# A change to a kernel

A Trainium2 kernel in raw Bass. Each change is traced through the code before it is run; then its result is given, and at the end why.

## The inputs

From the reference program:

~~~python
kernel_name = 'mk_vit_tower_postln_d1_tok_img1024_r4_00a3bc'
~~~

The reference program's inputs, by name, type and shape:

~~~text
x: float32 [64, 3, 96, 96]
L0_tok_W: float32 [256, 768]
L0_tok_b: float32 [256]
L0_tok_cls_token: float32 [1, 1, 256]
L0_tok_pos_embed: float32 [1, 37, 256]
L0_attn_Wq: float32 [256, 1024]
L0_attn_Wkv: float32 [256, 2048]
L0_attn_Wout: float32 [1024, 256]
L0_attn_b_out: float32 [256]
L0_attn_pos_emb: float32 [64, 64]
L0_ffn_router_w: float32 [256, 8]
L0_ffn_gate_w: float32 [8, 256, 256]
L0_ffn_up_w: float32 [8, 256, 256]
L0_ffn_down_w: float32 [8, 256, 256]
L0_ffn_shared_gate_w: float32 [256, 512]
L0_ffn_shared_up_w: float32 [256, 512]
L0_ffn_shared_down_w: float32 [512, 256]
~~~

## The kernel

This version passes the check below. Parts that the changes do not touch are left out, as marked.

~~~python
from contextlib import ExitStack
import concourse.bass as bass
from concourse import mybir
ALU = mybir.AluOpType
ACT = mybir.ActivationFunctionType
F32 = mybir.dt.float32
I16 = mybir.dt.int16
I32 = mybir.dt.int32
U32 = mybir.dt.uint32
AX_X = mybir.AxisListType.X
def vit_tower(nc, x, tok_w, tok_b, cls_token, pos_embed, wq, wkv, wout, b_out, cope_emb,
              router_w, gate_w, up_w, down_w, sh_gate_w, sh_up_w, sh_down_w, out):
    P = 128
    IMGS, CH, SIDE, _ = x.shape
    EMB, PD = tok_w.shape
# ... lines 16 to 18 left out
    KE = EMB // P
# ... lines 20 to 24 left out
    NEXP, _, FF = gate_w.shape
    SH = sh_gate_w.shape[1] // FF
    TOPK = 2
    TPG = 3
    ROWS = TPG * TOK
    G = -(-IMGS // TPG)
# ... lines 31 to 35 left out
    SCALE = float(DH) ** -0.5
    RNE = 12582912.0
    EPS = 1e-5
    SHIFTS = [32, 16, 8, 4, 2]
    REC = EMB + TOPK
    TOKENS = G * ROWS
    CAP = -(-G * ROWS // P) * P
    NT = (TOPK * G * ROWS - NEXP) // P + NEXP
    SLOTS = NEXP * CAP + NT * P
    assert NT % 4 == 2 and NEXP == 8 and SLOTS % P == 0 and G % 4 == 2
    assert TOK + 1 < 64 and FF == 256 and EMB == 256 and ROWS <= P
    with ExitStack() as ctx:
        def sb(name, shape, dt=F32):
            return ctx.enter_context(nc.sbuf_tensor(name, shape, dt))
        def sem(name):
            return ctx.enter_context(nc.semaphore(name))
        tokT = sb("tokT", [P, KP, EMB])
        wq_sb = sb("wq_sb", [P, KE, INNER])
        wkv_sb = sb("wkv_sb", [P, KE, 2 * INNER])
        wout_sb = sb("wout_sb", [P, FT, EMB])
        gu_sb = sb("gu_sb", [P, NEXP, KE, 2, FF])
        down_sb = sb("down_sb", [P, NEXP, KE, EMB])
        sgu_sb = sb("sgu_sb", [P, SH, KE, 2, FF])
        sdown_sb = sb("sdown_sb", [P, SH * KE, EMB])
        rw_sb = sb("rw_sb", [P, KE, NEXP])
        bout_b = sb("bout_b", [P, EMB])
        pe_nat = sb("pe_nat", [TOK + 2, EMB])
# ... lines 63 to 70 left out
        iota8 = sb("iota8", [P, NEXP])
# ... lines 72 to 76 left out
        htok = sb("htok", [P, EMB])
# ... lines 78 to 102 left out
        res1 = sb("res1", [P, EMB])
        h1 = sb("h1", [P, EMB])
# ... lines 105 to 110 left out
        rlg = sb("rlg", [P, NEXP])
        rexp = sb("rexp", [P, NEXP])
        rsum = sb("rsum", [P, 1])
        rinv = sb("rinv", [P, 1])
        rsc = sb("rsc", [P, NEXP])
        top = sb("top", [P, 8])
        topi = sb("topi", [P, 8], U32)
        topf = sb("topf", [P, 8])
        c1 = sb("c1", [P, NEXP])
        c2 = sb("c2", [P, NEXP])
        chosen = sb("chosen", [P, NEXP])
        earlier = sb("earlier", [P, NEXP])
        slot8 = sb("slot8", [P, NEXP])
        pick = sb("pick", [P, TOPK, NEXP])
        slotf = sb("slotf", [P, TOPK])
        idf = sb("idf", [P, 1])
        ids = sb("ids", [P, TOPK], U32)
        rec = sb("rec", [P, REC])
        slotu = sb("slotu", [P, TOPK], U32)
# ... lines 130 to 134 left out
        ones = sb("ones", [P, P])
        slot0 = sb("slot0", [P, NEXP])
        no_ids = sb("no_ids", [P, SLOTS // P], U32)
        tile_no = sb("tile_no", [P, NT])
        past = sb("past", [P, NT, NEXP])
        cnt = sb("cnt", [P, 3, NEXP])
        tl = sb("tl", [P, 3, NT])
        AT_ONCE = 6
        names = sb("names", [P, NT // 4])
        tile_experts = sb("tile_experts", [P, NT // 4], I32)
        tile_slot = sb("tile_slot", [P, NT], I32)
# ... lines 146 to 150 left out
        y_sb = spare[:, 4 * P:4 * P + 2 * EMB].rearrange("p (i e) -> p i e", i=2)
        xg = attn[:].rearrange("p h b j -> p (h b j)")[:, :4 * EMB].rearrange("p (b e) -> p b e", b=4)
        NB = 4
        last_a = wkv_sb[:].rearrange("p k n -> p (k n)")
        yc = last_a[:, :2 * NB * EMB].rearrange("p (b j e) -> p b j e", b=NB, j=TOPK)
        resc = last_a[:, 2 * NB * EMB:3 * NB * EMB].rearrange("p (b e) -> p b e", b=NB)
        outc = last_a[:, 3 * NB * EMB:].rearrange("p (b e) -> p b e", b=NB)
# ... lines 158 to 162 left out
        h1_d = nc.dram_tensor("h1_d", [TOPK * TOKENS, EMB], F32, kind="Internal").ap()
        rec_d = nc.dram_tensor("rec_d", [TOKENS, REC], F32, kind="Internal").ap()
        ids_d = nc.dram_tensor("ids_d", [SLOTS, 1], U32, kind="Internal").ap()
        y_d = nc.dram_tensor("y_d", [TOPK * TOKENS, EMB], F32, kind="Internal").ap()
# ... lines 167 to 169 left out
        ps_s = ctx.enter_context(nc.psum_tensor("ps_s", [P, 512], F32))
        ps_acc = ctx.enter_context(nc.psum_tensor("ps_acc", [P, 512], F32))
# ... lines 172 to 175 left out
        w_ffn = sem("w_ffn")
# ... lines 177 to 208 left out
        proj_done = sem("proj_done")
        res1_done = sem("res1_done")
        var1 = sem("var1")
        rstd1 = sem("rstd1")
        h1_ready = sem("h1_ready")
        h1t_done = sem("h1t_done")
        h1t_sb = sem("h1t_sb")
        rout_done = sem("rout_done")
        rlg_ready = sem("rlg_ready")
        rexp_ready = sem("rexp_ready")
        gu_done = sem("gu_done")
        thg_ready = sem("thg_ready")
        hid_ready = sem("hid_ready")
        hidt_done = sem("hidt_done")
        hidt_sb = sem("hidt_sb")
        ffn_done = sem("ffn_done")
# ... lines 225 to 230 stand in the diff
        ids_stored = sem("ids_stored")
        ids_left = sem("ids_left")
        ids_zeroed = sem("ids_zeroed")
        counted = sem("counted")
        tiles_ready = sem("tiles_ready")
        ids_taken = sem("ids_taken")
        ids_kept = sem("ids_kept")
        xg_zeroed = sem("xg_zeroed")
        tile_ids = [sem(f"tile_ids_{i}") for i in range(4)]
        tile_x = [sem(f"tile_x_{i}") for i in range(4)]
        tile_xt = sem("tile_xt")
        tile_xt_sb = sem("tile_xt_sb")
        tile_gu = sem("tile_gu")
        tile_tanh = sem("tile_tanh")
        tile_hid = sem("tile_hid")
        tile_hidt = sem("tile_hidt")
        tile_hidt_sb = sem("tile_hidt_sb")
        tile_y = sem("tile_y")
        tile_y_sb = sem("tile_y_sb")
        tile_stored = [sem(f"tile_stored_{i}") for i in range(4)]
        rec_in = [sem(f"rec_in_{i}") for i in range(NB)]
        res2_done = sem("res2_done")
        var2 = sem("var2")
        rstd2 = sem("rstd2")
        out_ready = sem("out_ready")
        stored = [sem(f"stored_{i}") for i in range(NB)]
        dve_tab = sem("dve_tab")
        dve_tile = sem("dve_tile")
        dve_last = sem("dve_last")
        dve_attn = sem("dve_attn")
        dve_soft = sem("dve_soft")
# ... lines 262 to 268 stand in the diff
            return isinstance(g, int) and g == 0
        x_rows = x.rearrange("b c (r i) w -> (b c r) (i w)", i=PATCH)
        out_rows = out.rearrange("b t e -> (b t) e")
        def split(t, a0, a1):
            return t[:ROWS, :, a0:a1].rearrange("p (k h) a -> p k h a", h=4)
        def halves(t, a0, a1):
            return t[:ROWS, :, a0:a1].rearrange("p (k h) a -> p k h a", h=HB)
        def apart(eng):
            eng.nop(nofuse=True)
        block = ctx.enter_context(nc.Block())
        @block.sync
        def _(sp):
            def load_x(g, row):
                if not first(g):
                    sp.wait_ge(xp_ready, g)
                sp.dma_start(x_sb[:, :], x_rows[bass.ds(row, XR), :]).then_inc(x_in, 16)
            def store_rows(g, row):
# ... lines 286 to 291 stand in the diff
            load_x(0, 0)
            sp.dma_start(pe_nat[:TOK, :], pos_embed[0]).then_inc(w_small, 16)
            sp.dma_start(pe_nat[TOK:TOK + 1, :], tok_b.rearrange("(a e) -> a e", a=1)).then_inc(w_small, 16)
            sp.dma_start(pe_nat[TOK + 1:, :], cls_token[0]).then_inc(w_small, 16)
            for h in range(2):
                sp.dma_start(cope_nat[DH * h:DH * h + DH, :], cope_emb).then_inc(w_small, 16)
            sp.dma_start(wq_sb[:, :, :], wq.rearrange("(t p) n -> p t n", p=P)).then_inc(w_q, 16)
            sp.dma_start(wkv_sb[:, :, :], wkv.rearrange("(t p) n -> p t n", p=P)).then_inc(w_kv, 16)
            sp.dma_start(wout_sb[:, :, :], wout.rearrange("(t p) n -> p t n", p=P)).then_inc(w_o, 16)
            load_x(1, XR)
            sp.dma_start(bout_b[:, :], b_out.partition_broadcast(P)).then_inc(w_o, 16)
            sp.dma_start(rw_sb[:, :, :], router_w.rearrange("(t p) e -> p t e", p=P)).then_inc(w_ffn, 16)
            for t in range(KE):
                rows = slice(P * t, P * t + P)
                for j, w in enumerate((sh_gate_w, sh_up_w)):
                    sp.dma_start(sgu_sb[:, :, t, j, :], w[rows, :].rearrange("p (s f) -> p s f", f=FF)
                                 ).then_inc(w_ffn, 16)
                for j, w in enumerate((gate_w, up_w)):
                    sp.dma_start(gu_sb[:, :, t, j, :], w[:, rows, :].rearrange("e p f -> p e f")
                                 ).then_inc(w_ffn, 16)
                sp.dma_start(down_sb[:, :, t, :], down_w[:, rows, :].rearrange("e p n -> p e n")
                             ).then_inc(w_ffn, 16)
            sp.dma_start(sdown_sb[:, :, :], sh_down_w.rearrange("(t p) n -> p t n", p=P)).then_inc(w_ffn, 16)
            sp.wait_ge(consts, N_CONSTS)
            sp.dma_start(ids_d.rearrange("(p n) o -> p (n o)", p=P), no_ids[:, :]).then_inc(ids_zeroed, 16)
# ... lines 317 to 325 stand in the diff
            sp.wait_ge(tiles_ready, 1)
# ... lines 327 to 332 stand in the diff
                    sp.wait_ge(ids_taken, t + 1)
                    load_ids(t + 4, b)
            for t in range(NT - 6, NT - 4):
                sp.wait_ge(ids_taken, t + 1)
                load_ids(t + 4, t % 4)
            by_token = y_d.rearrange("(j n) e -> n j e", j=TOPK)
            def load_rec(g, row, b):
                sp.dma_start(recc[:ROWS, b], rec_d[bass.ds(row, ROWS), :]).then_inc(rec_in[b], 16)
                sp.dma_start(yc[:ROWS, b], by_token[bass.ds(row, ROWS)]).then_inc(rec_in[b], 16)
            sp.wait_ge(rec_stored, 16 * G + 1)
            for b in range(4):
                sp.wait_ge(tile_stored[b], 16 * -(-(NT - b) // 4))
            for g in range(NB):
                load_rec(g, g * ROWS, g)
            with sp.Fori(1, G // NB) as four:
                for b in range(NB):
# ... lines 349 to 355 left out
            sp.wait_ge(h1_stored, 16 * TOPK * G)
        N_W_FFN = 16 * (2 + 5 * KE)
        @block.gpsimd
        def _(pool):
# ... lines 360 to 365 left out
            nc.gpsimd.iota(iota8[:], pattern=[[1, NEXP]], base=0, channel_multiplier=0,
                           allow_small_or_imprecise_dtypes=True).then_inc(consts, 1)
            nc.gpsimd.memset(ones[:], 1.0).then_inc(consts, 1)
            nc.gpsimd.memset(earlier_than[:], 1.0).then_inc(consts, 1)
            nc.gpsimd.memset(earlier[:], 0.0).then_inc(consts, 1)
            nc.gpsimd.memset(no_ids[:], TOPK * TOKENS).then_inc(consts, 1)
            for table, pattern, row in ((slot0, [[CAP, NEXP]], 0), (tile_no, [[1, NT]], 0), (idf, [[0, 1]], 1)):
                nc.gpsimd.iota(table[:], pattern=pattern, base=0, channel_multiplier=row,
# ... lines 374 to 377 left out
            nc.gpsimd.affine_select(out=same_img[:], in_=same_img[:], compare_op=ALU.is_ge, fill=0.0, base=0,
# ... lines 379 to 383 left out
            nc.gpsimd.affine_select(out=same_img[:], in_=same_img[:], compare_op=ALU.is_ge, fill=0.0,
                                    base=TOK - 1, pattern=[[TOK, TPG], [0, TOK]],
                                    channel_multiplier=-1).then_inc(consts, 1)
            def regroup(g):
                pool.wait_ge(x_in, g * 16 + 16)
                if not first(g):
                    pool.wait_ge(xt_done, g * 2)
                apart(pool)
                nc.gpsimd.tensor_copy(xp_sb[:, :, :].rearrange("p r (i w) -> p r i w", w=PATCH),
                                      x_sb[:, :].rearrange("p (i r w) -> p r i w", r=NPH, w=PATCH)
                                      ).then_inc(xp_ready, 1)
            def stage1(g):
                pool.wait_ge(ht_sb, g + 1)
                if first(g):
                    pool.wait_ge(w_o, 32)
                nc.gpsimd.tensor_tensor(htok[:ROWS], htok[:ROWS], bout_b[:ROWS], ALU.add).then_inc(htok_ready, 1)
            def norm(g, var, ve, rs, rstd):
# ... lines 401 to 407 stand in the diff
                        ids_d[:, :], bass.IndirectOffsetOnAxis(ap=slotu[:ROWS, j:j + 1], axis=0),
                        ids[:ROWS, j:j + 1], None).then_inc(ids_stored, 16)
            def numbers_left(f):
                if not first(f):
                    pool.wait_ge(ids_stored, f * 16 * TOPK)
                apart(pool)
                pool.nop().then_inc(ids_left, 1)
            regroup(0)
            regroup(1)
            stage1(0)
            pool.wait_ge(ids_zeroed, 16)
            def middle(t):
                if not isinstance(t, int) or t < G - 1:
                    regroup(t + 1)
                norm(t - 1, var1, ve1, rs1, rstd1)
                stage1(t)
# ... lines 424 to 432 left out
            LAST_ID = TOPK * TOKENS - 1
# ... lines 434 to 455 left out
            pool.wait_ge(h1_stored, 16 * TOPK * G)
# ... lines 457 to 469 left out
            with pool.Fori(1, NT // 4 - 1) as four:
# ... lines 471 to 473 left out
            for t in range(NT - 6, NT):
                if t + 2 < NT:
                    keep_ids(t + 2, (t + 2) // 4, (t + 2) % 4)
                scatter_y(t, t % 4)
            def norm_last(pair):
                pool.wait_ge(var2, pair + 1)
                of = bass.ds(pair * 2, 2)
                nc.gpsimd.tensor_tensor(rsc2[:ROWS, of], vec[:ROWS, of], neg_half[:ROWS].to_broadcast([ROWS, 2]),
# ... lines 482 to 485 left out
        def _(pe):
            def patches(g):
                if not first(g):
                    pe.wait_ge(v_ready, g * 2 - 1)
                if not isinstance(g, int) or g > 1:
# ... lines 491 to 493 left out
                for half, bank in enumerate([ps_s, ps_acc]):
# ... lines 495 to 531 left out
            def v_part(g, s):
                if s == 0 and not first(g):
                    pe.wait_ge(sum_read, g)
# ... lines 535 to 557 left out
            def attend(g, ahead):
# ... lines 559 to 574 left out
                            mm = nc.tensor.matmul(ps_e[odd * DH:odd * DH + DH, half,
                                                       f % 4 * ROWS:(f % 4 + 1) * ROWS],
                                                  v_sb[:ROWS, h * DH:h * DH + DH], attnT[:ROWS, h],
                                                  start=True, stop=True)
                    mm.then_inc(o_done, 1)
                if first(g):
                    pe.wait_ge(w_o, 32)
                for f in range(FT):
                    if f % 4 == 0:
                        pe.wait_ge(ot_sb, g * 2 + f // 4 + 1)
                    mm = nc.tensor.matmul(ps_s[:ROWS, :EMB], oT[:, f], wout_sb[:, f, :],
                                          start=(f == 0), stop=(f == FT - 1))
                mm.then_inc(proj_done, 1)
            def ffn(f, after, ahead):
                pe.wait_ge(v_ready, after * 2 + 2)
                pe.wait_ge(h1t_sb, f + 1)
                for k in range(KE):
# ... lines 592 to 597 stand in the diff
                        mm = nc.tensor.matmul(ps_g[:ROWS, (i + 1) % 2], h1T[:, k], sgu_sb[:, i, k],
                                              start=(k == 0), stop=(k == KE - 1))
# ... lines 600 to 605 stand in the diff
                    pe.wait_ge(hid_ready, f * NFF + i + 1)
                    for k in range(KE):
                        mm = nc.tensor.transpose([ps_t[:, 0], ps_s][i][:, k * ROWS:(k + 1) * ROWS],
                                                 hid[:ROWS, i % 2, k * P:(k + 1) * P], ident[:ROWS, :ROWS])
                    mm.then_inc(hidt_done, 1)
                    if ahead is not None and i == NFF - 1:
                        qk(ahead, 1)
                for i in range(NFF):
                    pe.wait_ge(hidt_sb, f * NFF + i + 1)
                    if i == 0:
                        pe.wait_ge(sum_read, f + 1)
                    for k in range(KE):
                        mm = nc.tensor.matmul(ps_acc[:ROWS, :EMB], hidT[:, i % 2, k, :ROWS], sdown_sb[:, i * KE + k],
                                              start=(i == 0 and k == 0), stop=(i == NFF - 1 and k == KE - 1))
                mm.then_inc(ffn_done, 1)
# ... lines 621 to 626 stand in the diff
                nc.tensor.matmul(ps_s[:ROWS, EMB:EMB + NEXP], ones[:ROWS, :ROWS], earlier[:ROWS],
                                 start=False, stop=True).then_inc(rank_done, 1)
            pe.wait_ge(w_tok, 16)
            pe.wait_ge(consts, N_CONSTS)
            for s, bank in enumerate([ps_g[:, 0], ps_g[:, 1], ps_t[:, 0]]):
                for j in range(2):
                    for m in range(KE):
                        mm = nc.tensor.transpose(bank[:, j * EMB + m * P:j * EMB + m * P + P],
                                                 w_nat[:, m, (2 * s + j) * P:(2 * s + j + 1) * P], ident[:])
                mm.then_inc(setup_t, 1)
            pe.wait_ge(w_small, 80)
            for m in range(KE):
                mm = nc.tensor.transpose(ps_t[:, 1, m * (TOK + 2):(m + 1) * (TOK + 2)],
                                         pe_nat[:, m * P:(m + 1) * P], ident[:TOK + 2, :TOK + 2])
            mm.then_inc(setup_t, 1)
            pe.wait_ge(setup_sb, 3)
            pe.wait_ge(tables, 8)
            pe.wait_ge(zeroed, 3)
            def before(t, ahead):
                score(t)
                v_part(t, 0)
                if not first(t):
                    attend(t - 1, t)
                cope_tables(t)
                if ahead is not None:
                    patches(ahead)
                if first(t):
                    pe.wait_ge(sim_sb, 2)
                v_part(t, 1)
                h_by_tokens(t)
                if not first(t):
                    normed(t - 1)
                if ahead is not None:
                    embed(ahead)
            patches(0)
            embed(0)
# ... lines 663 to 672 stand in the diff
            ffn(G - 3, G - 2, G - 1)
            before(G - 1, None)
            ffn(G - 2, G - 1, None)
# ... lines 676 to 684 stand in the diff
                for k in range(KE):
                    mm = nc.tensor.transpose(x_banks[b % 2][:, k * P:(k + 1) * P], xg[:, b, k * P:(k + 1) * P],
                                             ident[:])
                mm.then_inc(tile_xt, 1)
            def experts(four):
                named = nc.tensor.value_load(tile_experts[0:1, bass.ds(four, 1)], min_val=0,
                                             max_val=NEXP ** AT_ONCE - 1)
                of = []
                for n in range(AT_ONCE):
                    of.append(nc.tensor.snap(named >> (3 * n) & (NEXP - 1)))
                return of
            def gate_up_tile(t, i, e):
                pe.wait_ge(tile_xt_sb, t + 1)
                for k in range(KE):
                    mm = nc.tensor.matmul(ps_g[:, i], xgT[:, i, k],
                                          gu_sb[:, bass.ds(e, 1), k].rearrange("p o j f -> p (o j f)"),
                                          start=(k == 0), stop=(k == KE - 1))
                mm.then_inc(tile_gu, 1)
            def tile(turn, b, ahead, e, e_ahead):
                t, i = turn * 4 + b, b % 2
                pe.wait_ge(tile_hid, t + 1)
                for k in range(KE):
                    mm = nc.tensor.transpose(ps_t[:, i, k * P:(k + 1) * P], hid[:, i, k * P:(k + 1) * P], ident[:])
                mm.then_inc(tile_hidt, 1)
                if ahead >= 3:
                    transpose_x(t + 3, turn + (b + 3) // 4, (b + 3) % 4)
                if ahead >= 2:
                    gate_up_tile(t + 2, i, e_ahead)
                pe.wait_ge(tile_hidt_sb, t + 1)
                for k in range(KE):
                    mm = nc.tensor.matmul(ps_e[:, i, :EMB], hidT[:, i, k],
                                          down_sb[:, bass.ds(e, 1), k].rearrange("p o f -> p (o f)"),
                                          start=(k == 0), stop=(k == KE - 1))
# ... lines 718 to 723 stand in the diff
            transpose_x(2, 0, 2)
            gate_up_tile(1, 1, of[1])
            with pe.Fori(0, NT // 4 - 1) as four:
                of = experts(four)
                for b in range(4):
                    tile(four, b, 3, of[b], of[b + 2])
            of = experts(NT // 4 - 1) + [None, None]
            for n in range(6):
                t = NT - 6 + n
                tile(t // 4, t % 4, min(3, NT - 1 - t), of[n], of[n + 2])
        @block.scalar
        def _(act):
            def embed(g):
                for half, bank in enumerate([ps_s, ps_acc]):
                    act.wait_ge(xt_done, g * 2 + half + 1)
                    nc.scalar.copy(patT[:, half], bank[:, :NPH * XR].rearrange("p (c n) -> p c n", n=XR)
                                   ).then_inc(xt_sb, 1)
# ... lines 741 to 766 left out
            def h_by_tokens(g):
# ... lines 768 to 770 left out
                nc.scalar.copy(htok[:ROWS], ps_t[:ROWS, 1, :EMB]).then_inc(ht_sb, 1)
# ... lines 772 to 783 left out
            def spread(g):
                act.wait_ge(weights, g + 1)
                nc.scalar.copy(attn[:ROWS], lg[:ROWS].unsqueeze(2).to_broadcast([ROWS, HEADS, TPG, TOK])
                               ).then_inc(attn_ready, 1)
            def ffn(f, ahead):
# ... lines 789 to 799 left out
                for i in range(NFF):
                    act.wait_ge(hidt_done, f * NFF + i + 1)
                    nc.scalar.copy(hidT[:, i % 2, :, :ROWS],
                                   [ps_t[:, 0], ps_s][i][:, :KE * ROWS].rearrange("p (k r) -> p k r", k=KE)
# ... lines 804 to 846 left out
            x_banks = [ps_s, ps_acc]
            def x_in_sbuf(t, i):
                act.wait_ge(tile_xt, t + 1)
                nc.scalar.copy(xgT[:, i], x_banks[i][:, :EMB].rearrange("p (k r) -> p k r", k=KE)
# ... lines 851 to 854 left out
            def tile(t, i, ahead):
                act.wait_ge(tile_hidt, t + 1)
                nc.scalar.copy(hidT[:, i], ps_t[:, i, :EMB].rearrange("p (k r) -> p k r", k=KE)
# ... lines 858 to 868 left out
            with act.Fori(0, NT // 2 - 2) as pair:
                for i in range(2):
                    tile(pair * 2 + i, i, 3)
            for t in range(NT - 4, NT):
                tile(t, t % 2, min(3, NT - 1 - t))
            def store(g, row, b, lo):
                act.wait_ge(out_ready, g + 1)
                n = (ROWS - lo) // 16 * 16
                act.dma_start(out_rows[bass.ds(row, n), :], outc[lo:lo + n, b]).then_inc(stored[b], 16)
                act.dma_start(out_rows[bass.ds(row + n, ROWS - lo - n), :], outc[lo + n:ROWS, b]
# ... lines 879 to 889 left out
        def _(dve):
            class Steps:
                def __init__(self, sem, per):
                    self.sem, self.per, self.n = sem, per, 0
                def did(self, ins):
                    ins.then_inc(self.sem, 1)
                    self.n += 1
                def settle(self, g):
                    dve.wait_ge(self.sem, g * self.per + self.n)
                def end(self):
                    assert self.n == self.per, (self.n, self.per)
                    self.n = 0
            A = Steps(dve_attn, DVE_ATTN)
            S = Steps(dve_soft, DVE_SOFT)
            F = Steps(dve_ffn, DVE_FFN)
            V = nc.vector
            def embed(g):
                dve.wait_ge(emb_done, g + 1)
                for m in range(KE):
                    src = ps_t[:, 0, m * NPAT:(m + 1) * NPAT].rearrange("p (c b r) -> p c b r", c=NPH, b=TPG)
                    dst = hT[:, m, :, 1:].rearrange("p b (r c) -> p c b r", c=NPH)
                    pos = posb[:, m, 1:].rearrange("p (r c) -> p c r", c=NPH).unsqueeze(2).to_broadcast(
                        [P, NPH, TPG, NPH])
                    V.tensor_tensor(dst, src, pos, ALU.add).then_inc(hT_ready, 1)
# ... lines 914 to 916 left out
            def scores(g):
                for s, banks in enumerate([ps_g, ps_t]):
# ... lines 919 to 921 left out
                    for b in range(1, TPG):
                        apart(dve)
                        own = own_img[:ROWS, b:b + 1].unsqueeze(2).unsqueeze(3).to_broadcast([ROWS, 2, 4, TOK])
# ... lines 925 to 930 left out
            def cope(g, part):
                if part == 0:
                    dve.wait_ge(tanh_sb, g + 1)
                    A.did(V.tensor_scalar(gate[:ROWS, :, 1:1 + TOK], th[:ROWS], -0.5, 0.5, ALU.mult, ALU.add))
                if part == 1:
                    A.settle(g)
                    A.did(V.tensor_tensor_scan(flat(u)[:, ::-1], flat(scan_keep)[:, ::-1], flat(gate)[:, ::-1],
                                               0.0, ALU.mult, ALU.add))
                if part == 2:
                    A.settle(g)
                    A.did(V.tensor_scalar(flat(rr), flat(u), RNE, -RNE, ALU.add, ALU.add))
# ... lines 942 to 944 left out
                    A.did(V.tensor_tensor(flat(dI), flat(rr), flat(up), ALU.add))
                if part == 3:
# ... lines 947 to 953 left out
                    A.did(V.tensor_tensor(flat(q), flat(u), flat(dE), ALU.subtract))
# ... lines 955 to 970 left out
                if part == 6:
                    centre = table[:, :, :, 1:1 + TOK]
                    A.settle(g)
                    A.did(V.tensor_tensor(halves(nb, 0, TOK), halves(nb, 0, TOK), centre, ALU.subtract))
                    A.settle(g)
                    A.did(V.tensor_tensor(nb[:ROWS], q[:ROWS, :, 1:1 + TOK], nb[:ROWS], ALU.mult))
                    A.settle(g)
                    A.did(V.tensor_tensor(halves(nb, 0, TOK), halves(nb, 0, TOK), centre, ALU.add))
                if part == 7:
                    A.settle(g)
                    A.did(V.scalar_tensor_tensor(nb[:ROWS], simS[:ROWS], SCALE, nb[:ROWS], ALU.mult, ALU.add))
                    A.settle(g)
                    A.did(V.tensor_reduce(mx[:ROWS], nb[:ROWS], AX_X, ALU.max))
                    A.settle(g)
                    V.tensor_tensor(lg[:ROWS], nb[:ROWS], mx[:ROWS].unsqueeze(2).to_broadcast([ROWS, HEADS, TOK]),
                                    ALU.subtract).then_inc(logits, 1)
                    A.end()
            def attention(g):
                keep = same_img[:ROWS].rearrange("p b j -> p (b j)").unsqueeze(1).to_broadcast([ROWS, 4, ROWS])
                for s in range(4):
                    bank = (ps_g[:, s] if s < 2 else ps_t[:, s - 2])
                    dve.wait_ge(at_done, g * 4 + s + 1)
                    V.tensor_tensor(attnT[:ROWS, 4 * s:4 * s + 4],
                                    bank[:ROWS, :4 * ROWS].rearrange("p (h r) -> p h r", h=4), keep, ALU.mult
                                    ).then_inc(at_sb, 1)
            def softmax_norm(g):
                dve.wait_ge(exp_ready, g + 1)
                S.did(V.tensor_reduce(den[:ROWS], ex[:ROWS], AX_X, ALU.add))
# ... lines 999 to 1001 left out
                V.tensor_tensor(lg[:ROWS], ex[:ROWS], rden[:ROWS].unsqueeze(2).to_broadcast([ROWS, HEADS, TOK]),
                                ALU.mult).then_inc(weights, 1)
            def norm1(g):
                dve.wait_ge(proj_done, g + 1)
                dve.wait_ge(htok_ready, g + 1)
                V.tensor_tensor(res1[:ROWS], ps_s[:ROWS, :EMB], htok[:ROWS], ALU.add).then_inc(res1_done, 1)
# ... lines 1008 to 1013 left out
                V.tensor_scalar(ve1[:ROWS], mv1[:ROWS, 1:2], EPS, None, ALU.add).then_inc(var1, 1)
                if not first(g):
                    dve.wait_ge(h1_stored, g * 16 * TOPK)
                    dve.wait_ge(h1t_done, g)
                dve.wait_ge(rstd1, g + 1)
                V.tensor_scalar(h1[:ROWS], res1[:ROWS], mv1[:ROWS, 0:1], rs1[:ROWS], ALU.subtract, ALU.mult
                                ).then_inc(h1_ready, 1)
                S.end()
            def router(f, part):
                if part == 0:
                    dve.wait_ge(rout_done, f + 1)
                    F.did(V.tensor_reduce(rmax[:ROWS], ps_s[:ROWS, :NEXP], AX_X, ALU.max))
                    F.settle(f)
                    V.tensor_scalar(rlg[:ROWS], ps_s[:ROWS, :NEXP], rmax[:ROWS], None, ALU.subtract
                                    ).then_inc(rlg_ready, 1)
                if part == 1:
                    dve.wait_ge(rexp_ready, f + 1)
                    F.did(V.reciprocal(rinv[:ROWS], rsum[:ROWS]))
                    F.settle(f)
                    F.did(V.tensor_scalar(rsc[:ROWS], rexp[:ROWS], rinv[:ROWS], None, ALU.mult))
                    F.settle(f)
                    apart(dve)
                    F.did(V.max(top[:ROWS], rsc[:ROWS]))
                    F.settle(f)
                    apart(dve)
                    F.did(V.max_index(topi[:ROWS], top[:ROWS], rsc[:ROWS]))
                    F.settle(f)
                    F.did(V.tensor_copy(topf[:ROWS], topi[:ROWS]))
                    F.settle(f)
                    F.did(V.tensor_scalar(c1[:ROWS], iota8[:ROWS], topf[:ROWS, 0:1], None, ALU.is_equal))
                    F.did(V.tensor_scalar(c2[:ROWS], iota8[:ROWS], topf[:ROWS, 1:2], None, ALU.is_equal))
                    F.settle(f)
# ... lines 1046 to 1056 stand in the diff
                F.did(V.tensor_copy(ids[:ROWS, 0:1], idf[:ROWS]))
                F.did(V.tensor_scalar(ids[:ROWS, 1:2], idf[:ROWS], float(TOKENS), None, ALU.add))
                F.settle(f)
                F.did(V.tensor_tensor(pick[:ROWS, 0], c1[:ROWS], slot8[:ROWS], ALU.mult))
                F.did(V.tensor_tensor(pick[:ROWS, 1], c2[:ROWS], slot8[:ROWS], ALU.mult))
                F.did(V.tensor_scalar(idf[:ROWS], idf[:ROWS], float(ROWS), None, ALU.add))
# ... lines 1063 to 1070 stand in the diff
                F.did(V.scalar_tensor_tensor(sg[:ROWS, i % 2], thg[:ROWS, i % 2], 1.0, bank[:, :FF],
                                             ALU.add, ALU.mult))
# ... lines 1073 to 1079 stand in the diff
                router(f, 0)
                hidden(f, 0)
                router(f, 1)
                hidden(f, 1)
                part(6)
# ... lines 1085 to 1090 stand in the diff
                cope(t, 0)
                attention(t - 1)
                for part in range(1, 4):
                    cope(t, part)
                norm1(t - 1)
                cope(t, 4)
                cope(t, 5)
            for free in (sum_read, rec_stored):
                dve.nop().then_inc(free, 1)
            dve.wait_ge(setup_t, 4)
            dve.wait_ge(zeroed, 3)
            V.tensor_copy(posT[:], ps_t[:, 1, :KE * (TOK + 2)].rearrange("p (m t) -> p m t", m=KE)
                          ).then_inc(tables, 1)
            dve.wait_ge(tables, 1)
            for m in range(KE):
                V.tensor_scalar(posb[:, m, 1:], posT[:, m, 1:TOK], posT[:, m, TOK:TOK + 1], None, ALU.add
                                ).then_inc(tables, 1)
                V.tensor_tensor(hT[:, m, :, 0:1], posT[:, m, 0:1].unsqueeze(1).to_broadcast([P, TPG, 1]),
                                posT[:, m, TOK + 1:].unsqueeze(1).to_broadcast([P, TPG, 1]), ALU.add
# ... lines 1110 to 1116 left out
            embed(0)
            scores(0)
            for part in range(6):
                cope(0, part)
            embed(1)
            for part in range(6, 8):
                cope(0, part)
            middle(1)
            embed(2)
            with dve.Fori(2, G - 1) as t:
                ffn(t - 2, t - 1)
                middle(t)
                embed(t + 1)
            ffn(G - 3, G - 2)
            middle(G - 1)
            ffn(G - 2, G - 1)
            softmax_norm(G - 1)
# ... lines 1134 to 1175 stand in the diff
                                       ).then_inc(dve_tile, 1)
                dve.wait_ge(dve_tile, t + 1)
                V.scalar_tensor_tensor(hid[:, i], sg[:, i], 0.5, ps_g[:, i, FF:], ALU.mult, ALU.mult
                                       ).then_inc(tile_hid, 1)
            def y_tile(t, turn, b):
                if turn is not None:
                    dve.wait_ge(tile_stored[(b + 2) % 4], turn * 16)
                dve.wait_ge(tile_y, t + 1)
                V.tensor_copy(y_sb[:, b % 2], ps_e[:, b % 2, :EMB]).then_inc(tile_y_sb, 1)
            hidden_tile(0, 0)
            for t in range(4):
                hidden_tile(t + 1, (t + 1) % 2)
                y_tile(t, 1 if t >= 2 else None, t)
            with dve.Fori(1, NT // 4) as four:
                for b in range(4):
                    hidden_tile(four * 4 + b + 1, (b + 1) % 2)
                    y_tile(four * 4 + b, four + b // 2, b)
            hidden_tile(NT - 1, 1)
            y_tile(NT - 2, NT // 4, 0)
            y_tile(NT - 1, NT // 4, 1)
            L = Steps(dve_last, 8)
            def norm2(pair, turn, b, n):
# ... lines 1198 to 1201 left out
                V.tensor_scalar(outc[:ROWS, b + n], resc[:ROWS, b + n], mvc[:ROWS, b + n, 0:1],
                                rsc2[:ROWS, bass.ds(pair * 2 + n, 1)], ALU.subtract, ALU.mult).then_inc(out_ready, 1)
            def last_pass(pair, turn, b, before):
                for c in (b, b + 1):
                    dve.wait_ge(rec_in[c], (turn + 1) * 16 * 2)
                    L.did(V.scalar_tensor_tensor(resc[:ROWS, c], yc[:ROWS, c, 0], recc[:ROWS, c, EMB:EMB + 1],
                                                 recc[:ROWS, c, :EMB], ALU.mult, ALU.add))
# ... lines 1209 to 1211 left out
                for c in (b, b + 1):
                    L.did(V.scalar_tensor_tensor(resc[:ROWS, c], yc[:ROWS, c, 1], recc[:ROWS, c, EMB + 1:EMB + 2],
                                                 resc[:ROWS, c], ALU.mult, ALU.add))
# ... lines 1215 to 1225 left out
                V.tensor_scalar(vec[:ROWS, bass.ds(pair * 2, 2)], mvc[:ROWS, b:b + 2, 1], EPS, None, ALU.add
                                ).then_inc(var2, 1)
                L.end()
# ... lines 1229 to 1235 left out
            last = G // 2 - 1
            last_pass(last, G // NB, 0, (last - 1, G // NB - 1, 2))
            for n in range(2):
                norm2(last, G // NB, 0, n)
# ... lines 1240 to 1261 left out
~~~

## The check

Each version is built for the chip and then run in the instruction-level simulator with its race detector on. The run must end, and the outputs must be finite and agree with the reference within bounds. A version can fail by a data race, a semaphore race, a deadlock, NaN or inf, wrong values, a read of memory that it has not written, or a refusal by the build. The simulator fills memory that was never written with NaN and refuses most reads of bytes that still belong to an earlier tile.

## Change 1, to the kernel above

~~~diff
--- before.py
+++ after.py
@@ -225,6 +225,7 @@
         chosen_ready = sem("chosen_ready")
         rank_done = sem("rank_done")
         sum_read = sem("sum_read")
+        slots_ready = sem("slots_ready")
         rec_ready = sem("rec_ready")
         h1_stored = sem("h1_stored")
         rec_stored = sem("rec_stored")
@@ -262,7 +263,7 @@
         dve_ffn = sem("dve_ffn")
         DVE_ATTN = 24
         DVE_SOFT = 4
-        DVE_FFN = 19
+        DVE_FFN = 18
         NFF = SH
         N_CONSTS = 17
         def first(g):
@@ -286,6 +287,7 @@
                 sp.wait_ge(h1_ready, g + 1)
                 for j in range(TOPK):
                     sp.dma_start(h1_d[bass.ds(row + j * TOKENS, ROWS), :], h1[:ROWS]).then_inc(h1_stored, 16)
+            def store_rec(g, row):
                 sp.wait_ge(rec_ready, g + 1)
                 sp.dma_start(rec_d[bass.ds(row, ROWS), :], rec[:ROWS]).then_inc(rec_stored, 16)
             sp.dma_start(w_nat[:, :, :], tok_w.rearrange("(t p) d -> p t d", p=P)).then_inc(w_tok, 16)
@@ -317,9 +319,12 @@
             with sp.Fori(2, G - 1) as t:
                 load_x(t, t * XR)
                 store_rows(t - 2, (t - 2) * ROWS)
+                store_rec(t - 2, (t - 2) * ROWS)
             load_x(G - 1, (IMGS - TPG) * CH * NPH)
             for g in range(G - 3, G):
                 store_rows(g, g * ROWS)
+                if g < G - 1:
+                    store_rec(g, g * ROWS)
             def load_ids(t, b):
                 slot = nc.sync.value_load(tile_slot[0:1, bass.ds(t, 1)], min_val=0, max_val=SLOTS - P)
                 sp.dma_start(ids_in[:, b:b + 1], ids_d[bass.ds(slot, P), :]).then_inc(tile_ids[b], 16)
@@ -327,6 +332,7 @@
             sp.wait_ge(ids_stored, 16 * TOPK * G)
             for t in range(4):
                 load_ids(t, t)
+            store_rec(G - 1, (G - 1) * ROWS)
             with sp.Fori(0, NT // 4 - 1) as four:
                 for b in range(4):
                     t = four * 4 + b
@@ -401,7 +407,7 @@
                 pool.wait_ge(var, g + 1)
                 nc.gpsimd.tensor_tensor(rs[:ROWS], ve[:ROWS], neg_half[:ROWS], ALU.pow).then_inc(rstd, 1)
             def scatter(f):
-                pool.wait_ge(rec_ready, f + 1)
+                pool.wait_ge(slots_ready, f + 1)
                 apart(pool)
                 for j in range(TOPK):
                     nc.gpsimd.indirect_dma_start(
@@ -592,6 +598,7 @@
                     mm = nc.tensor.matmul(ps_s[:ROWS, :NEXP], h1T[:, k], rw_sb[:, k, :],
                                           start=(k == 0), stop=(k == KE - 1))
                 mm.then_inc(rout_done, 1)
+                last = isinstance(f, int) and f == G - 1
                 pe.wait_ge(ht_sb, after + 1)
                 def gate_up(i):
                     for k in range(KE):
@@ -600,6 +607,9 @@
                     mm.then_inc(gu_done, 1)
                 gate_up(0)
                 gate_up(1)
+                if last:
+                    rank(f)
+                    count()
                 if ahead is not None:
                     qk(ahead, 0)
                 for i in range(NFF):
@@ -621,6 +631,13 @@
                 if ahead is not None:
                     qk(ahead, 2)
                     qk(ahead, 3)
+                if not last:
+                    rank(f)
+            def count():
+                pe.wait_ge(slots_ready, G)
+                nc.tensor.matmul(ps_s[:, EMB:EMB + NEXP], ones[:ROWS, :], earlier[:ROWS], start=True, stop=True
+                                 ).then_inc(counted, 1)
+            def rank(f):
                 pe.wait_ge(chosen_ready, f + 1)
                 nc.tensor.matmul(ps_s[:ROWS, EMB:EMB + NEXP], earlier_than[:ROWS, :ROWS], chosen[:ROWS],
                                  start=True, stop=False)
@@ -663,10 +680,10 @@
             for part in range(4):
                 qk(0, part)
             before(0, 1)
-            pe.wait_ge(w_ffn, N_W_FFN)
             for part in range(4):
                 qk(1, part)
             before(1, 2)
+            pe.wait_ge(w_ffn, N_W_FFN)
             with pe.Fori(2, G - 1) as t:
                 ffn(t - 2, t - 1, t)
                 before(t, t + 1)
@@ -676,9 +693,6 @@
             attend(G - 1, None)
             normed(G - 1)
             ffn(G - 1, G - 1, None)
-            pe.wait_ge(rec_ready, G)
-            nc.tensor.matmul(ps_s[:, EMB:EMB + NEXP], ones[:ROWS, :], earlier[:ROWS], start=True, stop=True
-                             ).then_inc(counted, 1)
             x_banks = [ps_s, ps_acc]
             def transpose_x(t, turn, b):
                 pe.wait_ge(tile_x[b], turn * 16 + 16)
@@ -718,6 +732,7 @@
                 mm.then_inc(tile_y, 1)
             pe.wait_ge(tiles_ready, 1)
             transpose_x(0, 0, 0)
+            pe.wait_ge(sum_read, G + 1)
             transpose_x(1, 0, 1)
             of = experts(0)
             gate_up_tile(0, 0, of[0])
@@ -1046,11 +1061,12 @@
                     V.tensor_tensor(chosen[:ROWS], c1[:ROWS], c2[:ROWS], ALU.add).then_inc(chosen_ready, 1)
             def hidden_sum(f):
                 dve.wait_ge(rec_stored, f * 16 + 1)
-                dve.wait_ge(ids_left, f + 1)
                 dve.wait_ge(ffn_done, f + 1)
                 V.tensor_tensor(rec[:ROWS, :EMB], ps_acc[:ROWS, :EMB], h1[:ROWS], ALU.add).then_inc(sum_read, 1)
-                F.did(V.tensor_copy(rec[:ROWS, EMB:EMB + TOPK], top[:ROWS, :TOPK]))
+                dve.wait_ge(sum_read, f + 2)
+                V.tensor_copy(rec[:ROWS, EMB:EMB + TOPK], top[:ROWS, :TOPK]).then_inc(rec_ready, 1)
             def slots(f):
+                dve.wait_ge(ids_left, f + 1)
                 dve.wait_ge(rank_done, f + 1)
                 F.did(V.tensor_tensor(slot8[:ROWS], ps_s[:ROWS, EMB:EMB + NEXP], slot0[:ROWS], ALU.add))
                 F.did(V.tensor_tensor(earlier[:ROWS], earlier[:ROWS], chosen[:ROWS], ALU.add))
@@ -1063,8 +1079,7 @@
                 F.settle(f)
                 F.did(V.tensor_reduce(slotf[:ROWS], pick[:ROWS], AX_X, ALU.add))
                 F.settle(f)
-                V.tensor_copy(slotu[:ROWS], slotf[:ROWS]).then_inc(rec_ready, 1)
-                F.end()
+                V.tensor_copy(slotu[:ROWS], slotf[:ROWS]).then_inc(slots_ready, 1)
             def hidden(f, i):
                 bank = ps_g[:ROWS, (i + 1) % 2]
                 dve.wait_ge(thg_ready, f * NFF + i + 1)
@@ -1073,7 +1088,54 @@
                 F.settle(f)
                 V.scalar_tensor_tensor(hid[:ROWS, i % 2], sg[:ROWS, i % 2], 0.5, bank[:, FF:],
                                        ALU.mult, ALU.mult).then_inc(hid_ready, 1)
+            def tiles():
+                W = Steps(dve_tab, 0)
+                dve.wait_ge(counted, 1)
+                tiles_of, through, one8 = cnt[:, 0], cnt[:, 1], cnt[:, 2]
+                W.did(V.tensor_scalar(tiles_of, ps_s[:, EMB:EMB + NEXP], (P - 1) / 2, 1.0 / P, ALU.add, ALU.mult))
+                W.did(V.memset(one8, 1.0))
+                W.settle(0)
+                W.did(V.tensor_scalar(tiles_of, tiles_of, RNE, -RNE, ALU.add, ALU.add))
+                W.settle(0)
+                W.did(V.tensor_tensor_scan(through, one8, tiles_of, 0.0, ALU.mult, ALU.add))
+                W.settle(0)
+                by_tile = [P, NT, NEXP]
+                W.did(V.tensor_tensor(past[:], tile_no[:].unsqueeze(2).to_broadcast(by_tile),
+                                      through.unsqueeze(1).to_broadcast(by_tile), ALU.is_ge))
+                W.settle(0)
+                W.did(V.tensor_reduce(tl[:, 0], past[:], AX_X, ALU.add))
+                W.settle(0)
+                W.did(V.tensor_tensor(past[:], past[:], tiles_of.unsqueeze(1).to_broadcast(by_tile), ALU.mult))
+                W.settle(0)
+                W.did(V.tensor_reduce(tl[:, 1], past[:], AX_X, ALU.add))
+                W.settle(0)
+                W.did(V.tensor_tensor(tl[:, 1], tile_no[:], tl[:, 1], ALU.subtract))
+                W.did(V.tensor_scalar(tl[:, 2], tl[:, 0], float(CAP), None, ALU.mult))
+                W.settle(0)
+                W.did(V.scalar_tensor_tensor(tl[:, 2], tl[:, 1], float(P), tl[:, 2], ALU.mult, ALU.add))
+                W.did(V.tensor_scalar(tl[:, 0], tl[:, 0], float(NEXP - 1), None, ALU.min))
+                W.settle(0)
+                W.did(V.tensor_copy(tile_slot[:], tl[:, 2]))
+                of_place = [tl[:, 0, n:n + NT - AT_ONCE + 1:4] for n in range(AT_ONCE)]
+                W.did(V.tensor_copy(names[:], of_place[-1]))
+                for n in range(AT_ONCE - 2, -1, -1):
+                    W.settle(0)
+                    W.did(V.scalar_tensor_tensor(names[:], names[:], float(NEXP), of_place[n], ALU.mult, ALU.add))
+                W.settle(0)
+                W.did(V.tensor_copy(tile_experts[:], names[:]))
+                W.settle(0)
+                V.nop().then_inc(tiles_ready, 1)
             def ffn(f, g):
+                if isinstance(f, int) and f == G - 1:
+                    router(f, 0)
+                    router(f, 1)
+                    slots(f)
+                    tiles()
+                    hidden(f, 0)
+                    hidden(f, 1)
+                    hidden_sum(f)
+                    F.end()
+                    return
                 def part(n):
                     if g is not None:
                         cope(g, n)
@@ -1085,6 +1147,7 @@
                 hidden_sum(f)
                 part(7)
                 slots(f)
+                F.end()
             def middle(t):
                 softmax_norm(t - 1)
                 scores(t)
@@ -1134,42 +1197,6 @@
             attention(G - 1)
             norm1(G - 1)
             ffn(G - 1, None)
-            W = Steps(dve_tab, 0)
-            dve.wait_ge(counted, 1)
-            tiles_of, through, one8 = cnt[:, 0], cnt[:, 1], cnt[:, 2]
-            W.did(V.tensor_scalar(tiles_of, ps_s[:, EMB:EMB + NEXP], (P - 1) / 2, 1.0 / P, ALU.add, ALU.mult))
-            W.did(V.memset(one8, 1.0))
-            W.settle(0)
-            W.did(V.tensor_scalar(tiles_of, tiles_of, RNE, -RNE, ALU.add, ALU.add))
-            W.settle(0)
-            W.did(V.tensor_tensor_scan(through, one8, tiles_of, 0.0, ALU.mult, ALU.add))
-            W.settle(0)
-            by_tile = [P, NT, NEXP]
-            W.did(V.tensor_tensor(past[:], tile_no[:].unsqueeze(2).to_broadcast(by_tile),
-                                  through.unsqueeze(1).to_broadcast(by_tile), ALU.is_ge))
-            W.settle(0)
-            W.did(V.tensor_reduce(tl[:, 0], past[:], AX_X, ALU.add))
-            W.settle(0)
-            W.did(V.tensor_tensor(past[:], past[:], tiles_of.unsqueeze(1).to_broadcast(by_tile), ALU.mult))
-            W.settle(0)
-            W.did(V.tensor_reduce(tl[:, 1], past[:], AX_X, ALU.add))
-            W.settle(0)
-            W.did(V.tensor_tensor(tl[:, 1], tile_no[:], tl[:, 1], ALU.subtract))
-            W.did(V.tensor_scalar(tl[:, 2], tl[:, 0], float(CAP), None, ALU.mult))
-            W.settle(0)
-            W.did(V.scalar_tensor_tensor(tl[:, 2], tl[:, 1], float(P), tl[:, 2], ALU.mult, ALU.add))
-            W.did(V.tensor_scalar(tl[:, 0], tl[:, 0], float(NEXP - 1), None, ALU.min))
-            W.settle(0)
-            W.did(V.tensor_copy(tile_slot[:], tl[:, 2]))
-            of_place = [tl[:, 0, n:n + NT - AT_ONCE + 1:4] for n in range(AT_ONCE)]
-            W.did(V.tensor_copy(names[:], of_place[-1]))
-            for n in range(AT_ONCE - 2, -1, -1):
-                W.settle(0)
-                W.did(V.scalar_tensor_tensor(names[:], names[:], float(NEXP), of_place[n], ALU.mult, ALU.add))
-            W.settle(0)
-            W.did(V.tensor_copy(tile_experts[:], names[:]))
-            W.settle(0)
-            V.nop().then_inc(tiles_ready, 1)
             def hidden_tile(t, i):
                 dve.wait_ge(tile_tanh, t + 1)
                 V.scalar_tensor_tensor(sg[:, i], thg[:, i], 1.0, ps_g[:, i, :FF], ALU.add, ALU.mult
~~~

### Trace

1. Hunks in order.
 - Semaphore `slots_ready` is added; `DVE_FFN` goes from 19 to 18.
 - SP: `store_rec` is split from `store_rows`; the last rec store moves behind the first four `load_ids`.
 - Pool: `scatter` waits on `slots_ready` instead of `rec_ready`.
 - PE: `rank` and `count` become functions. For f = G-1 they run after `gate_up(1)` (bank `ps_s`); otherwise `rank` stays at the end of `ffn`.
 - PE: the `w_ffn` wait moves past `before(1, 2)`; the old `rec_ready` wait and count matmul go; `sum_read >= G + 1` is added before `transpose_x(1, 0, 1)`.
 - DVE: the `ids_left` wait moves from `hidden_sum` to `slots`; the weight copy into `rec` carries `rec_ready`; `slotu` carries `slots_ready`; `tiles()` moves into the last `ffn`, ahead of `hidden`.

2. Does 18 match the steps? `router` part 0 has 1. Part 1 has rinv, rsc, max, max_index, topf, c1, c2, which is 7. The two `hidden` calls have 2. `slots` has slot8, earlier, two ids, two picks, idf, slotf, which is 8. The total is 18. In the last trip the running n goes 1, 8, 16, 18, and each `settle` waits for exactly what has been issued. `F.end()` stands after the last did on both paths.

3. `hidden_sum(f)`: the add increments `sum_read`, which began at 1 from the DVE nop, so it reaches f + 2. `dve.wait_ge(sum_read, f + 2)` then precedes the copy that raises `rec_ready`. So `rec_ready >= f + 1` covers both column ranges of `rec`. Reuse is held by `rec_stored >= f * 16 + 1`: f=0 needs 1 (the nop), f=1 needs 17, and f=G-1 needs 16(G-1)+1, which is `store_rec(G-2)`, issued in SP's static loop. Only one rec DMA is in flight at a time.

4. `top` is read by the copy outside F now. Could `max` of trip f+1 overwrite it early? Between them `slots(f)` settles on later DVE instructions, on a strict FIFO engine, so the reader has passed.

5. `ids` and `slotu` are overwritten only in `slots`, and `ids_left >= f + 1` now stands at its head. Both writes follow it. `rec` needs no such wait, because the scatter does not read it. The scatter's sources are covered: `ids` is settled before the `slotu` copy, and the copy raises `slots_ready`.

6. Did anyone lean on `rec_ready` meaning that slots had read `ps_s`? The PE's next write to `ps_s` after `rank(t-2)` is the projection in `attend(t-1, t)`. It is fed by `attn_ready`, from `weights`, which DVE raises in `softmax_norm(t-1)`, after `slots(t-2)` with its settled read of `slot8`. `patches(t+1)` comes after `attend` in PE order. Lines 491 to 493 are left out, but this chain does not need them. `ps_acc` is guarded by `sum_read >= g` in `v_part`: at t=2 that is 2, so `hidden_sum(0)` is done.

7. Last `ffn` on PE, bank `ps_s`. Router logits go to columns 0 to 7. `rank` waits `chosen_ready >= G`, which follows DVE's settled reads of the logits. Its second matmul continues the group, and no other `ps_s` matmul lies between. `count` waits `slots_ready >= G`; the slot8 read and the update of `earlier` are settled before that increment. Its `start=True` resets the written bits on all partitions of the bank, so the eight columns are overwritten rather than added.

8. Does the transpose for i=1 into `ps_s` meet the read in `tiles()`? It waits `hid_ready >= f * NFF + 2`, which DVE raises in `hidden(f, 1)`, after all of `tiles()`. That removes a bank collision.

9. Is there a cycle? DVE's router needs `rout_done` and the ACT exponent; `slots` needs PE's `rank`; `tiles` needs PE's `count`; PE's `hid_ready` wait comes after both. `gate_up(0)` and `gate_up(1)` precede `rank`, so ACT's tanh inputs exist in whichever order ACT takes tanh and exp. `ids_left` of G: the old code also needed it before `hidden_sum(G-1)` could finish, so Pool's order cannot hang on that result unless through lines 424 to 432, which are not printed.

10. SP: after `store_rows(G-1)` it waits `tiles_ready` and `ids_stored`, neither of which needs the last rec. Then come four loads, then `store_rec(G-1)` waiting `rec_ready >= G`. PE's remaining `ffn` work needs nothing from SP, so that wait ends, and later `ids_taken` waits follow. The final `rec_stored >= 16 * G + 1` still counts G stores before `rec_d` is read.

11. Tile work can now begin while `ffn(G-1)` runs. SP writes `ids_in`; Pool may gather into `xg`, an alias of `attn`. PE's reads of `attn` are in `attend(G-1)`, before `rank(G-1)` in PE order, and `tiles_ready` depends on that rank. `hidT`, `xgT`, `hid` and `y_sb` are written only after PE tile instructions that stand behind the whole `ffn`. The aliases in lines 146 to 150 and 158 to 162, and the code around `keep_ids`, are not printed.

12. PSUM at the handover. `transpose_x(0, ...)` writes `ps_s`: DVE's reads ended at `tiles_ready`, and ACT's copy of hidT is covered by `hidt_sb`, which PE waited for. `transpose_x(1, ...)` writes `ps_acc`, read by `hidden_sum(G-1)`; `pe.wait_ge(sum_read, G + 1)` matches its increment to (G-1)+2. `gate_up_tile` writes `ps_g`, whose last DVE reads raised `hid_ready`, and the tanh reads lie before those.

13. The later `w_ffn` wait: `rw_sb`, `sgu_sb` and `sdown_sb` are first read in `ffn(0, ...)`, the first trip of the loop directly below it. `before` touches none of them. `count` reads `ones[:ROWS, :]` and `earlier[:ROWS]`, giving 128 output partitions, as `tiles()` reads.

14. Every removed wait has a counterpart in the printed code. The riskiest new access is `transpose_x(1, 0, 1)` writing `ps_acc` beside `hidden_sum(G-1)`; `pe.wait_ge(sum_read, G + 1)` closes it. What remains open is only unprinted aliasing in the early gather phase. The forecast is that the version passes.

Verdict before the run: it passes the check (chance of passing: 86 in 100).

### Result

The version passed the check.

## Why change 1 passed

A near version failed with a data race:

~~~text
PsumBankConflict: PSUM bank conflict (core 0): PE WRITE(ps_acc) and the earlier DVE READ(ps_acc) both use PSUM bank 7, partitions 0-31, and nothing orders them: the earlier instruction is DVE instruction #1567 and engine PE is only synchronized with DVE instructions through #1566.
Prior Instruction I-3225 : DVE TensorTensor wait:S[ffn_done]>=22 out=[dt.float32@rec_set:[[258, 111], [1, 256]]] in=[dt.float32@ps_acc_set:[[512, 111], [1, 256]], dt.float32@h1_set:[[256, 111], [1, 256]]] op=AluOpType.add  update:S[sum_read]++1
[cut]
~~~

From that version to this one:

~~~diff
--- before.py
+++ after.py
@@ -733,4 +733,5 @@
             pe.wait_ge(tiles_ready, 1)
             transpose_x(0, 0, 0)
+            pe.wait_ge(sum_read, G + 1)
             transpose_x(1, 0, 1)
             of = experts(0)
~~~

The weakest place is the handover of `ps_acc`. `tiles()` now runs ahead of `hidden_sum(f)` in the last `ffn`, so `tiles_ready` no longer tells PE that DVE has finished `V.tensor_tensor(rec[:ROWS, :EMB], ps_acc[:ROWS, :EMB], h1[:ROWS], ALU.add)`. `transpose_x(1, 0, 1)` writes `x_banks[1]`, which is `ps_acc`.

In the kernel before, `hidden_sum` came first, then `slots`, whose `slotu` copy raised `rec_ready`; PE waited `rec_ready, G` before the count matmul, and `tiles_ready` came later still.

Now `pe.wait_ge(sum_read, G + 1)` does that work. The DVE nop gives 1 and each of G sums gives 1, so G + 1 means that the last sum has completed.

The near version lacks only that line. Its message names the DVE add waiting `S[ffn_done]>=22`, so f is 21 and G is 22, and PE synchronized only through #1566, one short of #1567. The cut message does not print the PE instruction; it is likely the transpose of `transpose_x(1, 0, 1)`.

The deciding rule stands in the message and in the Trainium skill's PSUM page: two engines must not touch one bank and quadrant at once. A chip was not run.

The trace in hindsight. The forecast was right. Step 12 decided it: it paired `transpose_x(1, ...)` with the read in `hidden_sum(G-1)` and matched G + 1 to (G-1)+2. Step 2's total of 1 + 7 + 2 + 8 = 18 recounts correctly, as does the last trip's 1, 8, 16, 18.

Step 6 rests partly on left-out code: the `attn_ready` wait in `attend` and the body of `score` are not printed. Step 11's account of `attn` and the gather rests on left-out lines too, and step 9 says the same of lines 424 to 432. The pass settles those doubts for the simulator only.

To carry over. When work that raises a "ready" semaphore is moved ahead of another reader of a PSUM bank on the same engine, check whether the bank's next writer relied on that semaphore, and recount the wait that replaces it, including any initial increment.
